# A change to a kernel

A Trainium2 kernel in raw Bass. Each change is traced through the code before it is run; then its result is given, and at the end why.

## The inputs

From the reference program:

~~~python
kernel_name = 'mk_decoder_preln_d1_seqx_r4_b667c4'
~~~

The reference program's inputs, by name, type and shape:

~~~text
x: float32 [4, 512, 256]
ctx_1024: float32 [4, 1601, 256]
L0_attn_Wz_f: float32 [256, 256]
L0_attn_bz_f: float32 [256]
L0_attn_Wh_f: float32 [256, 256]
L0_attn_bh_f: float32 [256]
L0_attn_Wz_b: float32 [256, 256]
L0_attn_bz_b: float32 [256]
L0_attn_Wh_b: float32 [256, 256]
L0_attn_bh_b: float32 [256]
L0_attn_W_out: float32 [512, 256]
L0_attn_b_out: float32 [256]
L0_xattn_Wq: float32 [256, 256]
L0_xattn_Wk: float32 [256, 256]
L0_xattn_Wv: float32 [256, 256]
L0_ffn_Wq: float32 [256, 512]
L0_ffn_bq: float32 [512]
L0_ffn_bn_gamma: float32 [64]
L0_ffn_bn_beta: float32 [64]
L0_ffn_sub_key0: float32 [32, 32]
L0_ffn_sub_key1: float32 [32, 32]
L0_ffn_expert_down: float32 [256, 256]
L0_ffn_expert_up: float32 [256, 256]
~~~

## The kernel

This version passes the check below. Parts that the changes do not touch are left out, as marked.

~~~python
import concourse.bass as bass
from concourse import mybir
from contextlib import ExitStack
F32 = mybir.dt.float32
F32R = mybir.dt.float32r
ALU = mybir.AluOpType
ACT = mybir.ActivationFunctionType
AX = mybir.AxisListType
P = 128
BATCH, SEQ, D = 4, 512, 256
TOKENS = BATCH * SEQ
TPB = SEQ // P
TILES = TOKENS // P
DC = D // P
CTX = 1601
CT = -(-CTX // P)
CLAST = CTX - (CT - 1) * P
CPAD = CTX + CTX % 2
PIECES = DC * -(-CTX // SEQ) + (CT - 1) // 2 + 1
# ... lines 20 to 22 left out
HEADS, QD = 8, 64
HALF = QD // 2
KEYS, TOPK, EXPERTS = 32, 4, 256
QC = HEADS * QD // P
ATT_SCALE = float(D) ** -0.5
class Stage:
# ... lines 29 to 34 left out
    def sem(self, name):
        return self.ctx.enter_context(self.nc.semaphore(f"{self.name}_{name}"))
def context_pieces(d, keep, b):
# ... lines 38 to 40 left out
    for k in range(DC):
        for a in range(0, CTX, SEQ):
            e = min(a + SEQ, CTX)
# ... lines 44 to 58 left out
def rstd_head(dve, link, var, ve):
    link(dve.tensor_scalar(ve, var, LN_EPS, None, ALU.add))
def rstd_tail(dve, link, ve, root, y, t, u, rstd):
    link(dve.reciprocal(y, root))
    link(dve.tensor_tensor(t, y, y, ALU.mult))
    link(dve.scalar_tensor_tensor(out=u, in0=t, scalar=-0.5, in1=ve, op0=ALU.mult, op1=ALU.mult))
    return dve.scalar_tensor_tensor(out=rstd, in0=u, scalar=1.5, in1=y, op0=ALU.add, op1=ALU.mult)
def stage_gru(nc, keep, d):
# ... lines 67 to 69 left out
    with ExitStack() as ctx:
        st = Stage(nc, ctx, "gru")
# ... lines 72 to 77 left out
        bias = st.sb("bias", [P, 4, DC])
# ... lines 79 to 85 left out
        xTh = st.sb("xTh", [P, 2, DC, SEQ], F32R)
        xTl = st.sb("xTl", [P, 2, DC, SEQ], F32R)
        z, c, sg, r, g = (st.sb(n, [P, 2, SEQ]) for n in ("z", "c", "sg", "r", "g"))
        hT = st.sb("hT", [P, 2, 2 * DC, SEQ])
        pT = st.ps("pT", [P, DC, SEQ])
        pP = st.ps("pP", [P, 4, SEQ])
# ... lines 92 to 94 left out
        ld_x = [st.sem(f"ld_x{b}") for b in range(BATCH)]
        ld_w, ld_wa, ld_small, ld_wout, ld_ctx = (st.sem(n) for n in ("ld_w", "ld_wa", "ld_small", "ld_wout", "ld_ctx"))
        dve_chain, ident_set, ident_ready = st.sem("dve_chain"), st.sem("ident_set"), st.sem("ident_ready")
        ve_ready, root_ready, nbias_ready = st.sem("ve_ready"), st.sem("root_ready"), st.sem("nbias_ready")
        wh_ready, wl_ready = st.sem("wh_ready"), st.sem("wl_ready")
        prep_mm, prep_hi, prep_lo = st.sem("prep_mm"), st.sem("prep_hi"), st.sem("prep_lo")
        xn_ready, xT_mm, xTh_ready, xTl_ready = (st.sem(n) for n in ("xn_ready", "xT_mm", "xTh_ready", "xTl_ready"))
        proj_mm, gates, relu_ready, g_ready, zg_ready, h_ready = (
            st.sem(n) for n in ("proj_mm", "gates", "relu_ready", "g_ready", "zg_ready", "h_ready"))
        ve2_ready, x0_mm, x0_high, x0_low, q0_mm, q0_high = (
            st.sem(n) for n in ("ve2_ready", "x0_mm", "x0_high", "x0_low", "q0_mm", "q0_high"))
        xb_ready, out_mm, x2_ready = st.sem("xb_ready"), st.sem("out_mm"), st.sem("x2_ready")
        ld_piece = [st.sem(f"ld_piece{n}") for n in range(RAW)]
        piece_hi, piece_lo, pad_set = st.sem("piece_hi"), st.sem("piece_lo"), st.sem("pad_set")
# ... lines 109 to 114 left out
        with nc.Block() as block:
# ... lines 116 to 126 left out
            def _(pool):
# ... lines 128 to 138 left out
                for b in range(BATCH):
                    for u in range(UNITS):
# ... lines 141 to 147 left out
                        pool.tensor_tensor(z[:, u % 2], z[:, u % 2], g[:, u % 2], ALU.mult).then_inc(zg_ready, 1)
                        if u == 1:
                            pool.wait_ge(xn_ready, b + 1)
                            xb = x_all[:, b * TPB:(b + 1) * TPB, :]
                            pool.tensor_tensor(xb, xb, bout[:].unsqueeze(1).broadcast_to([P, TPB, D]),
                                               ALU.add).then_inc(xb_ready, 1)
            @block.scalar
            def _(act):
                for m, n in enumerate(("Wz_f", "Wh_f", "Wz_b", "Wh_b")):
                    act.dma_start(w[:, m], d[n].rearrange("(k p) n -> p k n", p=P)).then_inc(ld_w, 16)
                act.dma_start(bias[:], d["gate_bias"]).then_inc(ld_small, 16)
# ... lines 159 to 183 left out
                for b in range(BATCH):
                    for u in range(UNITS):
# ... lines 186 to 194 left out
                        act.activation(z[:, u % 2], zp, ACT.Sigmoid,
                                       bias=bias[:, 2 * way, ch:ch + 1]).then_inc(gates, 1)
                        act.activation(c[:, u % 2], zp, ACT.Sigmoid, scale=-1.0,
                                       bias=nbias[:, 2 * way, ch:ch + 1]).then_inc(gates, 1)
# ... lines 199 to 201 left out
                        act.activation(sg[:, u % 2], pP[:, (2 * n + 1) % 4], ACT.Sigmoid,
                                       bias=bias[:, 2 * way + 1, ch:ch + 1]).then_inc(gates, 1)
# ... lines 204 to 214 left out
            def _(dve):
# ... lines 216 to 227 left out
                def normalise(b):
                    if b >= 2:
                        dve.wait_ge(xT_mm, b - 1)
                    for t in range(TPB):
                        i = b * TPB + t
                        last = dve.tensor_scalar(xn[:, b % 2, t], x_all[:, i], mv1[:, i, 0:1], rstd[:, i:i + 1],
                                                 ALU.subtract, ALU.mult)
# ... lines 235 to 244 left out
                for n, (a, e) in enumerate(groups):
# ... lines 246 to 248 left out
                    dve.tensor_scalar(ve[:, a:e], mv1[:, a:e, 1], LN_EPS, None, ALU.add).then_inc(ve_ready, 1)
# ... lines 250 to 256 left out
                dve.tensor_scalar(nbias[:], bias[:], -1.0, None, ALU.mult).then_inc(nbias_ready, 1)
# ... lines 258 to 262 left out
                def scan(b, u):
# ... lines 264 to 268 left out
                    keepg, add = c[:, u % 2], z[:, u % 2]
                    if u >= DC:
                        keepg, add = c[:, u % 2, ::-1], z[:, u % 2, ::-1]
                    dve.tensor_tensor_scan(hT[:, b % 2, u], keepg, add, 0.0, ALU.mult, ALU.add).then_inc(h_ready, 1)
                def residual(b):
                    dve.wait_ge(xb_ready, b + 1)
                    xb = x_all[:, b * TPB:(b + 1) * TPB, :]
                    if b < BATCH - 1:
                        for n in range(2):
                            dve.wait_ge(out_mm, TPB * b + 2 * (n + 1))
                            last = dve.tensor_tensor(xb[:, 2 * n:2 * n + 2], pO[:, n], xb[:, 2 * n:2 * n + 2], ALU.add)
                    else:
                        for t in range(TPB):
                            dve.wait_ge(out_mm, TPB * b + t + 1)
                            last = dve.tensor_tensor(xb[:, t], last_bank(t), xb[:, t], ALU.add)
# ... lines 284 to 287 left out
                for b in range(BATCH):
                    for u in range(UNITS):
# ... lines 290 to 292 left out
                        dve.tensor_scalar(r[:, u % 2], hp, bias[:, 2 * way + 1, ch:ch + 1], 0.0,
                                          ALU.add, ALU.max).then_inc(relu_ready, 1)
# ... lines 295 to 297 left out
                        dve.scalar_tensor_tensor(out=g[:, u % 2], in0=sg[:, u % 2], scalar=0.5, in1=r[:, u % 2],
                                                 op0=ALU.min, op1=ALU.add).then_inc(g_ready, 1)
# ... lines 300 to 305 left out
                        if u == 0 and b >= 2:
                            residual(b - 2)
                            if b == 2:
                                dve.tensor_scalar(ve[:, 0:TPB], mv2[:, 0:TPB, 1], LN_EPS, None, ALU.add)\
# ... lines 310 to 317 left out
                for t in range(TPB):
                    last = dve.tensor_scalar(xn[:, 0, t], x_all[:, t], mv2[:, t, 0:1], rstd[:, t:t + 1],
                                             ALU.subtract, ALU.mult)
# ... lines 321 to 402 left out
def stage_attention(nc, keep, d):
# ... lines 404 to 407 left out
    KB = -(-CPAD // SEQ)
    RING = 3
    GROUPS = [range(i, min(i + 4, CT)) for i in range(0, CT, 4)]
    NG = len(GROUPS)
# ... lines 412 to 435 left out
    with ExitStack() as ctx:
        st = Stage(nc, ctx, "att")
        ve, root, y0, t0, u0, rstd = (st.sb(n, [P, TILES]) for n in ("ve", "root", "y0", "t0", "u0", "rstd"))
        xn = st.sb("xn", [P, TPB, D])
        qT1 = [st.sb(n, [P, DC, SEQ], F32R) for n in ("qT1h", "qT1l")]
        qT = (qT0, qT1)
# ... lines 442 to 451 left out
        pS = st.ps("pS", [P, KB * SEQ])
        pA = st.ps("pA", [P, SEQ])
        pR = st.ps("pR", [P, RING, SEQ])
        dve_chain, root_ready, ve_ready, xn_ready = (st.sem(n) for n in ("dve_chain", "root_ready", "ve_ready", "xn_ready"))
        ld_piece = [st.sem(f"ld_piece{n}") for n in range(RAW)]
        piece_hi, piece_lo, pad_set = st.sem("piece_hi"), st.sem("piece_lo"), st.sem("pad_set")
        bank_full, bank_high, bank_free = st.sem("bank_full"), st.sem("bank_high"), st.sem("bank_free")
        score_mm, max_ready, exp_ready, rinv_ready = (st.sem(n) for n in ("score_mm", "max_ready", "exp_ready", "rinv_ready"))
        value_mm, val_ready, x3_ready = st.sem("value_mm"), st.sem("val_ready"), st.sem("x3_ready")
# ... lines 461 to 469 left out
        def half(it, which, n):
# ... lines 471 to 474 left out
            if kind == "Q":
                return qT[a % 2][which][:, i], bank
            if kind == "P":
                rows = CLAST if GROUPS[i][-1] == CT - 1 else P
                m = len(GROUPS[i])
                return pT[which][0:rows, GROUPS[i][0]:GROUPS[i][0] + m], \
                    bank[0:rows, 0:m * P].rearrange("p (t n) -> p t n", n=P)
            return vT[which][:, a % 2], bank[:, 0:DC * P].rearrange("p (t n) -> p t n", n=P)
        def wait_overwrite(eng, it):
            kind, a, i = it
            if kind == "X" and a >= 2:
                eng.wait_ge(bank_full, place[("Q", a - 1, DC - 1)] + 1)
            elif kind == "Q" and a >= 2:
                eng.wait_ge(score_mm, KB * TPB * (a - 1))
            elif kind == "P" and a >= 1:
                eng.wait_ge(value_mm, NG * (a - 1) + i + 1)
            elif kind == "V" and a >= 2:
                eng.wait_ge(bank_full, place[("O", a - 2, 0)] + 1)
        with nc.Block() as block:
# ... lines 494 to 512 left out
            def _(act):
# ... lines 514 to 521 left out
                def values(g):
# ... lines 523 to 526 left out
                    act.activation(val[:, g % 2], pA[:, 0:D], ACT.Copy, scale=rinv[:, g % 2:g % 2 + 1])\
                        .then_inc(val_ready, 1)
                for g in range(TILES + 2):
                    if 0 <= g - 2 < TILES:
                        values(g - 2)
                    for it in SLOTS[g]:
                        if it[0] == "E":
# ... lines 534 to 537 left out
                            act.activation(prob[:, g % 2], pS[:, 0:CTX], ACT.Exp, bias=nmax[:, g % 2:g % 2 + 1],
                                           scale=ATT_SCALE, accum_out=rowsum[:, g % 2:g % 2 + 1]).then_inc(exp_ready, 1)
                        elif it[0] not in "AO":
# ... lines 541 to 553 left out
            def _(dve):
# ... lines 555 to 562 left out
                def normalise(b):
                    if b >= 2:
                        dve.wait_ge(bank_full, place[("X", b - 1, DC - 1)] + 1)
                    for t in range(TPB):
                        i = (b % BATCH) * TPB + t
                        mv = mv2 if b < BATCH else mv3
                        last = dve.tensor_scalar(xn[:, t], x_all[:, i], mv[:, i, 0:1], rstd[:, i:i + 1],
                                                 ALU.subtract, ALU.mult)
# ... lines 571 to 577 left out
                def output(g):
                    n = place[("O", g, 0)]
                    dve.wait_ge(bank_full, n + 1)
                    dve.tensor_tensor(x_all[:, g], pR[:, n % RING, 0:D], x_all[:, g], ALU.add).then_inc(bank_free, 1)
# ... lines 582 to 584 left out
                def row_max(g):
                    h = g % 2
                    for j in range(KB):
                        dve.wait_ge(score_mm, KB * g + j + 1)
                        last = dve.tensor_reduce(mx[:, h, j:j + 1], pS[:, j * SEQ:min((j + 1) * SEQ, CTX)], AX.X, ALU.max)
                    link(last)
                    link(dve.tensor_reduce(tmax[:, h:h + 1], mx[:, h], AX.X, ALU.max))
                    dve.tensor_scalar(nmax[:, h:h + 1], tmax[:, h:h + 1], -ATT_SCALE, None, ALU.mult).then_inc(max_ready, 1)
# ... lines 593 to 598 left out
                dve.tensor_scalar(ve[:, TPB:], mv2[:, TPB:, 1], LN_EPS, None, ALU.add).then_inc(ve_ready, 1)
                for g in range(TILES + 2):
# ... lines 601 to 608 left out
                    for it in SLOTS[g]:
                        if it[0] == "O":
                            output(it[1])
                        elif it[0] not in "AE":
# ... lines 613 to 618 left out
                    if g == TPB + 1:
                        dve.wait_ge(x3_ready, TPB)
                        dve.tensor_scalar(ve[:, 0:TPB], mv3[:, 0:TPB, 1], LN_EPS, None, ALU.add).then_inc(ve_ready, 1)
# ... lines 622 to 626 left out
            def _(pe):
                def scores(g):
                    b, t = g // TPB, g % TPB
                    if b >= 1:
                        pe.wait_ge(bank_free, place[("Q", b, DC - 1)] + 1)
                    if b >= 1 and t == 0:
                        pe.wait_ge(piece_lo, PIECES * b)
                        pe.wait_ge(pad_set, 2)
                    if g >= 1:
                        pe.wait_ge(exp_ready, g)
                    for j in range(KB):
                        a, e = j * SEQ, min((j + 1) * SEQ, CPAD)
                        split_products(pe, pS[:, a:e], [
                            (tuple(q[:, k, t * P:(t + 1) * P] for q in qT[b % 2]),
                             (cTh[b % 2][:, k, a:e], cTl[b % 2][:, k, a:e])) for k in range(DC)]).then_inc(score_mm, 1)
                def item(it):
                    kind, a, i = it
                    if kind == "A":
# ... lines 645 to 647 left out
                        for kt in GROUPS[i]:
# ... lines 649 to 664 left out
                    elif kind == "Q":
# ... lines 666 to 669 left out
                    elif kind == "P":
                        pe.wait_ge(exp_ready, a + 1)
                        for m, kt in enumerate(GROUPS[i]):
# ... lines 673 to 675 left out
                    elif kind == "V":
# ... lines 677 to 684 left out
                for g in range(TILES + 2):
                    if g < TILES:
                        scores(g)
# ... lines 688 to 690 left out
def stage_ffn(nc, keep, d):
    x_all, ident, mv3 = keep["x"], keep["ident"], keep["mv3"]
    wqh, wql = keep["wqh"], keep["wql"]
    PER = 2
    GROUPS = TILES // PER
    HALVES = 2 * HEADS
# ... lines 697 to 699 left out
    COLS = PER * P
    WEIGH, SUM = 5, 3
    PB = 3
    QS = BATCH * QC
    ES = BATCH * DC
    with ExitStack() as ctx:
        st = Stage(nc, ctx, "ffn")
# ... lines 707 to 709 left out
        bq = st.sb("bq", [P, QC])
# ... lines 711 to 718 left out
        xTs = [keep["xT0"]] + [[st.sb(f"xT{b}{n}", [P, DC, SEQ], F32R) for n in "hl"] for b in range(1, BATCH)]
        qT = st.sb("qT", [P, QC, TOKENS])
        gT = st.sb("gT", [P, DC, TOKENS])
        stats = st.sb("stats", [P, QS, 6])
        mv, avg = st.sb("mv", [P, 2]), st.sb("avg", [P, 2])
        nmean, diff, bve, broot, by, bt, bu, brstd = (
            st.sb(n, [P, 1]) for n in ("nmean", "diff", "bve", "broot", "by", "bt", "bu", "brstd"))
        bn = st.sb("bn", [P, 2])
        sq = st.sb("sq", [P, QC, COLS])
        n2, nroot, ny, nt, nu, ninv = (st.sb(n, [P, 2, PER * HALVES]) for n in ("n2", "nroot", "ny", "nt", "nu", "ninv"))
        s = st.sb("s", [P, 2, PER, HALVES, ROW])
        picked = st.sb("picked", [P, PER, HALVES, ROW])
        top = st.sb("top", [P, 2, PER, HALVES, 2 * TOPK])
        e = st.sb("e", [P, 2, PER, HALVES, KEYS])
        etop = st.sb("etop", [P, 2, PER, HALVES, TOPK])
        total = st.sb("total", [P, PER, HEADS, 2])
        inv = st.sb("inv", [P, PER, HEADS, 2])
        both = st.sb("both", [P, PER * HEADS])
        raw1 = st.sb("raw1", [P, PER * HEADS, FIRSTS])
        sum1, rest, restn = (st.sb(n, [P, PER, HEADS]) for n in ("sum1", "rest", "restn"))
        first = st.sb("first", [P, 2, PER, HEADS, FIRSTS])
        second = st.sb("second", [P, 2, PER, HEADS, KEYS])
        clamped = st.sb("clamped", [P, 2, PER])
# ... lines 742 to 744 left out
        pT = pW = st.ps("pT", [P, DC, SEQ])
        pO = st.ps("pO", [P, 2, SEQ])
        pS = st.ps("pS", [P, 2, SEQ])
        pK = pN = st.ps("pK", [P, SEQ])
        pB = st.ps("pB", [P, SEQ])
        def query_bank(n):
            return pO[:, n % 4] if n % 4 < 2 else pS[:, n % 4 - 2]
        def expert_bank(m):
            return pO[:, m % 4] if m % 4 < 2 else pT[:, m % 4 - 2]
        ld_down, ld_small, ld_key, ld_up = st.sem("ld_down"), st.sem("ld_small"), st.sem("ld_key"), st.sem("ld_up")
        zeroed, pair_ready, const_ready, dve_chain = (st.sem(n) for n in ("zeroed", "pair_ready", "const_ready", "dve_chain"))
        ve_ready, root_ready, down_high, down_low = (st.sem(n) for n in ("ve_ready", "root_ready", "down_high", "down_low"))
        keyn_ready, key_mm, key_ready = st.sem("keyn_ready"), st.sem("key_mm"), st.sem("key_ready")
        xn_ready, xT_mm, xTh_ready, xTl_ready = (st.sem(n) for n in ("xn_ready", "xT_mm", "xTh_ready", "xTl_ready"))
# ... lines 759 to 766 stand in the diff
            st.sem(n) for n in ("weights_ready", "prod_ready", "prod_done", "weight_mm", "h_ready", "out_mm"))
# ... lines 768 to 775 stand in the diff
            return eng.tensor_tensor(prod[:, i % PB, a:b].rearrange("p h (i j) -> p h i j", j=KEYS),
                                     first[:, n % 2, t, a:b].unsqueeze(3).broadcast_to(shape),
                                     second[:, n % 2, t, a:b].unsqueeze(2).broadcast_to(shape), ALU.mult)
        with nc.Block() as block:
            @block.sync
            def _(sp):
                sp.dma_start(bq[:], d["fbq"]).then_inc(ld_small, 16)
                sp.dma_start(affine[:], d["bn"]).then_inc(ld_small, 16)
                sp.dma_start(down[:], d["downT"].rearrange("(k p) n -> p k n", p=P)).then_inc(ld_down, 16)
                sp.wait_ge(zeroed, 1)
                for h in range(2):
                    for half in range(2):
                        q = (2 * h + half) * HALF
# ... lines 789 to 795 left out
            @block.gpsimd
            def _(pool):
                pool.memset(key[:], 0.0).then_inc(zeroed, 1)
                pool.memset(pair[:], 0.0).then_inc(pair_ready, 1)
                pool.memset(group_of[:], 0.0).then_inc(const_ready, 1)
                for n, off in enumerate((0, QD, -QD)):
                    pool.wait_ge(pair_ready, n + 1)
                    pool.affine_select(out=pair[:], in_=pair[:], compare_op=ALU.not_equal, fill=0.5, base=off,
                                       pattern=[[-1, P]], channel_multiplier=1).then_inc(pair_ready, 1)
                pool.wait_ge(const_ready, 1)
                pool.wait_ge(pair_ready, 4)
                for q in range(4):
# ... lines 808 to 813 stand in the diff
                for i in range(TILES):
                    n, t = i // PER, i % PER
                    if t == 0:
                        for j in range(max(i - ADD, 0), i - ADD + PER):
                            add_output(j)
                    pool.wait_ge(weights_ready, n + 1)
                    if i >= PB:
                        pool.wait_ge(weight_mm, i - PB + 1)
                    if i < LASTS:
                        outer(pool, i, 0, HEADS // 2).then_inc(prod_ready, 1)
                        pool.wait_ge(prod_ready, i + 1)
                        last = prod[:, i % PB, 0, EXPERTS - 1:EXPERTS]
                        pool.tensor_tensor(last, last, clamped[:, n % 2, t:t + 1], ALU.add).then_inc(prod_done, 1)
# ... lines 827 to 832 left out
            def _(act):
# ... lines 834 to 841 left out
                for b in range(BATCH):
                    for j in range(QC):
                        n = b * QC + j
                        act.wait_ge(query_mm, n + 1)
                        act.activation(qT[:, j, b * SEQ:(b + 1) * SEQ], query_bank(n), ACT.Identity,
                                       bias=bq[:, j:j + 1]).then_inc(query_read, 1)
                        if j == 1 and b + 1 < BATCH:
                            high(b + 1)
                    if b == 0:
                        act.wait_ge(ve_ready, 2)
                        act.activation(kroot[:], k2[:], ACT.Sqrt).then_inc(root_ready, 1)
                        act.wait_ge(ld_down, 16)
                        act.activation(dnh[:], down[:], ACT.Copy).then_inc(down_high, 1)
                act.wait_ge(ve_ready, 3)
                act.activation(broot[:], bve[:], ACT.Sqrt).then_inc(root_ready, 1)
# ... lines 857 to 868 stand in the diff
                    act.wait_ge(n2_ready, n + 1)
                    act.activation(nroot[:, n % 2], n2[:, n % 2], ACT.Sqrt).then_inc(nroot_ready, 1)
                def exponentials(i):
                    n, t = i // PER, i % PER
                    act.wait_ge(s_ready, i + 1)
                    if n >= 2:
                        act.wait_ge(weights_ready, n - 1)
                    act.activation(e[:, n % 2, t], s[:, n % 2, t, :, 0:KEYS], ACT.Exp).then_inc(e_ready, 1)
                def read_output(i):
                    act.wait_ge(out_mm, i + 1)
# ... lines 879 to 895 stand in the diff
                        if i - WEIGH - 1 >= 0:
# ... lines 897 to 904 stand in the diff
            def _(dve):
                chained = [0]
                def note(ins):
                    ins.then_inc(dve_chain, 1)
                    chained[0] += 1
                    return chained[0]
                def need(count):
                    dve.wait_ge(dve_chain, count)
                def link(ins):
                    need(note(ins))
                def normalise(b):
                    if b >= 3:
                        dve.wait_ge(xT_mm, b - 2)
                    for t in range(TPB):
                        i = b * TPB + t
                        last = dve.tensor_scalar(xn[:, b % 2, t], x_all[:, i], mv3[:, i, 0:1], rstd[:, i:i + 1],
                                                 ALU.subtract, ALU.mult)
# ... lines 922 to 927 left out
                dve.tensor_scalar(ve[:, TPB:], mv3[:, TPB:, 1], LN_EPS, None, ALU.add).then_inc(ve_ready, 1)
# ... lines 929 to 932 left out
                link(dve.tensor_tensor(keysq[:], key[:], key[:], ALU.mult))
                link(dve.tensor_reduce(ku[:], keysq[:], AX.X, ALU.add))
                dve.tensor_scalar(k2[:], ku[:], NORM_EPS ** 2, None, ALU.max).then_inc(ve_ready, 1)
                for b in range(BATCH):
                    for j in range(QC):
                        n = b * QC + j
                        dve.wait_ge(query_read, n + 1)
                        last = dve.bn_stats(stats[:, n], qT[:, j, b * SEQ:(b + 1) * SEQ])
# ... lines 941 to 944 left out
                    if b == 0:
# ... lines 946 to 948 left out
                        dve.tensor_scalar(keyn[:], key[:], kinv[:], None, ALU.mult).then_inc(keyn_ready, 1)
# ... lines 950 to 955 left out
                dve.bn_aggr(mv[:], stats[:]).then_inc(mv_ready, 1)
                dve.wait_ge(avg_mm, 1)
                dve.tensor_scalar(avg[:, 1:2], pB[:, 1:2], BN_EPS, None, ALU.add)
                dve.tensor_scalar(nmean[:], pB[:, 0:1], -1.0, None, ALU.mult)
                link(dve.tensor_tensor(diff[:], mv[:, 0:1], pB[:, 0:1], ALU.subtract))
                dve.tensor_scalar(bve[:], diff[:], diff[:], avg[:, 1:2], ALU.mult, ALU.add).then_inc(ve_ready, 1)
                dve.wait_ge(ve_ready, 3)
                dve.wait_ge(root_ready, 3)
                link(rstd_tail(dve, link, bve[:], broot[:], by[:], bt[:], bu[:], brstd[:]))
                link(dve.tensor_tensor(bn[:, 0:1], affine[:, 0:1], brstd[:], ALU.mult))
                dve.tensor_scalar(bn[:, 1:2], bn[:, 0:1], nmean[:], affine[:, 1:2], ALU.mult, ALU.add).then_inc(bn_ready, 1)
                dve.wait_ge(bn_ready, 1)
# ... lines 968 to 974 stand in the diff
                        .then_inc(n2_ready, 1)
                def inverse_norm_steps(n):
                    h = n % 2
                    yy, t, u = ny[:, h], nt[:, h], nu[:, h]
                    dve.wait_ge(nroot_ready, n + 1)
                    a = note(dve.reciprocal(yy, nroot[:, h]))
                    yield
                    need(a)
                    a = note(dve.tensor_tensor(t, yy, yy, ALU.mult))
                    yield
                    need(a)
                    a = note(dve.scalar_tensor_tensor(out=u, in0=t, scalar=-0.5, in1=n2[:, h], op0=ALU.mult,
                                                      op1=ALU.mult))
                    yield
                    need(a)
# ... lines 990 to 996 stand in the diff
                    need(norms_at[n])
                    if n >= 2:
                        dve.wait_ge(e_ready, PER * (n - 1))
                    scale = ninv[:, h, t * HALVES:(t + 1) * HALVES].unsqueeze(2).broadcast_to([P, HALVES, KEYS])
                    dve.tensor_tensor(s[:, h, t, :, 0:KEYS], pS[:, i % 2].rearrange("p (g k) -> p g k", k=KEYS),
                                      scale, ALU.mult).then_inc(s_ready, 1)
                    between()
                    dve.wait_ge(s_ready, i + 1)
                    if n >= 2:
                        dve.wait_ge(etop_ready, n - 1)
                    for g in range(HALVES):
                        last = dve.max(top[:, h, t, g], s[:, h, t, g])
                    last.then_inc(top_ready, 1)
                    dve.wait_ge(top_ready, i + 1)
# ... lines 1011 to 1017 stand in the diff
                    ex = e[:, h].rearrange("p t (h s) k -> p (t h) s k", s=2)
                    dve.wait_ge(etop_ready, n + 1)
                    sums = note(dve.tensor_reduce(total[:].rearrange("p t h s -> p (t h s)"),
                                                  etop[:, h].rearrange("p t g k -> p (t g) k"), AX.X, ALU.add))
                    dve.wait_ge(e_ready, PER * (n + 1))
                    need(picked_at[PER * n + PER - 1])
                    own = note(dve.scalar_tensor_tensor(out=raw1[:], in0=mark[:, :, 0, 0:FIRSTS], scalar=ABOVE / 2,
                                                        in1=ex[:, :, 0, 0:FIRSTS], op0=ALU.is_gt, op1=ALU.mult))
                    need(sums)
                    inverse = note(dve.reciprocal(inv[:], total[:]))
                    if n >= 2:
                        dve.wait_ge(prod_done, 2 * PER * (n - 1))
                    dve.scalar_tensor_tensor(out=second[:, h].rearrange("p t h k -> p (t h) k"),
                                             in0=mark[:, :, 1, 0:KEYS], scalar=ABOVE / 2, in1=ex[:, :, 1],
                                             op0=ALU.is_gt, op1=ALU.mult)
                    need(own)
                    owned = note(dve.tensor_reduce(sum1[:].rearrange("p t h -> p (t h)"), raw1[:], AX.X, ALU.add))
                    need(inverse)
                    product = note(dve.tensor_tensor(both[:].rearrange("p (t h) -> p t h", t=PER), inv[:, :, :, 0],
                                                     inv[:, :, :, 1], ALU.mult))
# ... lines 1038 to 1042 left out
                    left = note(dve.tensor_tensor(restn[:], rest[:], inv[:, :, :, 0], ALU.mult))
                    next(norm_step)
                    need(left)
                    dve.tensor_reduce(clamped[:, h], restn[:], AX.X, ALU.add)
                    need(product)
                    dve.tensor_tensor(first[:, h].rearrange("p t h i -> p (t h) i"), raw1[:],
                                      both[:].unsqueeze(2).broadcast_to([P, PER * HEADS, FIRSTS]),
                                      ALU.mult).then_inc(weights_ready, 1)
                    next(norm_step)
                def shared_products(i):
                    n, t = i // PER, i % PER
                    dve.wait_ge(weights_ready, n + 1)
                    dve.wait_ge(weight_mm, i - PB + 1)
                    a = note(outer(dve, i, 0, 1))
                    outer(dve, i, 1, SHARE)
                    last = prod[:, i % PB, 0, EXPERTS - 1:EXPERTS]
                    need(a)
                    dve.tensor_tensor(last, last, clamped[:, n % 2, t:t + 1], ALU.add).then_inc(prod_done, 1)
                def weigh(i):
                    dve.wait_ge(weight_mm, i + 1)
                    if i >= 2:
                        dve.wait_ge(out_mm, i - 1)
                    dve.tensor_tensor(hT[:, i % 2], pW[:, i % 2, 0:DC * P].rearrange("p (c n) -> p c n", n=P),
                                      gT[:, :, i * P:(i + 1) * P], ALU.mult).then_inc(h_ready, 1)
                def output(i):
                    dve.wait_ge(out_mm, i + 1)
                    dve.wait_ge(y_ready, i)
                    dve.tensor_tensor(x_all[:, i], pO[:, i % 2, 0:D], x_all[:, i], ALU.add).then_inc(y_ready, 1)
                norms_at, picked_at = [], []
                normed(0)
                normed(1)
                squares(0)
                for _ in inverse_norm_steps(0):
                    pass
# ... lines 1077 to 1094 stand in the diff
                def transposes(b):
                    pe.wait_ge(xn_ready, b)
                    if b >= 2:
                        pe.wait_ge(xTl_ready, b - 1)
                    for k in range(DC):
                        for t in range(TPB):
                            last = pe.transpose(pT[:, k, t * P:(t + 1) * P], xn[:, b % 2, t, k * P:(k + 1) * P],
                                                ident[:])
                    last.then_inc(xT_mm, 1)
                def expert_product(m):
                    b, c = m // DC, m % DC
                    if m < 2:
                        pe.wait_ge(query_read, QS - 3 + m)
                    elif m < 4:
                        pe.wait_ge(xTl_ready, BATCH - 1)
                    else:
                        pe.wait_ge(gelu_ready, m - 3)
                    split_products(pe, expert_bank(m), [
                        ((dnh[:, k, c * P:(c + 1) * P], dnl[:, k, c * P:(c + 1) * P]), (xTs[b][0][:, k], xTs[b][1][:, k]))
                        for k in range(DC)]).then_inc(expert_mm, 1)
                def norms(n):
                    pe.wait_ge(sq_ready, n + 1)
                    if n >= 1:
                        pe.wait_ge(n2_ready, n)
                    for t in range(PER):
                        for c in range(QC):
                            a = t * HALVES + 4 * c
# ... lines 1122 to 1128 stand in the diff
                        last = pe.matmul(pS[:, i % 2, c * P:(c + 1) * P], qT[:, c, i * P:(i + 1) * P], keyT[:],
                                         start=True, stop=True)
                    last.then_inc(score_mm, 1)
                def sum_heads(i):
                    if i >= 2:
                        pe.wait_ge(h_ready, i - 1)
                    pe.wait_ge(prod_done, 2 * (i + 1))
                    for c in range(DC):
                        for h in range(HEADS):
                            last = pe.matmul(pW[:, i % 2, c * P:(c + 1) * P], prod[:, i % PB, h, c * P:(c + 1) * P],
                                             ident[:], start=(h == 0), stop=(h == HEADS - 1))
                    last.then_inc(weight_mm, 1)
                def mix(i):
                    pe.wait_ge(h_ready, i + 1)
                    if i >= 2:
                        if i - 2 < POOL_ADDS:
                            pe.wait_ge(out_read, i - 1)
                        else:
                            pe.wait_ge(y_ready, i - 1)
                    for c in range(DC):
                        last = pe.matmul(pO[:, i % 2, 0:D], hT[:, i % 2, c], up[:, c], start=(c == 0), stop=(c == DC - 1))
                    last.then_inc(out_mm, 1)
                for b in range(BATCH):
                    if b >= 1:
                        pe.wait_ge(xTl_ready, b)
                    for j in range(QC):
                        n = b * QC + j
# ... lines 1156 to 1165 left out
                pe.wait_ge(down_low, 1)
                expert_product(0)
                pe.wait_ge(pair_ready, 4)
                pe.wait_ge(mv_ready, 1)
                pe.matmul(pB[:, 0:2], pair[:], mv[:], start=True, stop=True).then_inc(avg_mm, 1)
                for m in range(1, 3):
                    expert_product(m)
                pe.wait_ge(const_ready, 6)
                pe.wait_ge(key_ready, 1)
                pe.wait_ge(query_read, QS)
                scores(0)
                norms(0)
# ... lines 1178 to 1197 stand in the diff
        keep = {"x": st.sb("x", [P, TILES, D]), "ident": st.sb("ident", [P, P]), "mv2": st.sb("mv2", [P, TILES, 2]),
                "mv3": st.sb("mv3", [P, TILES, 2])}
        for n in ("Mh", "Ml", "WvTh", "WvTl"):
            keep[n] = st.sb(n, [P, DC, D], F32R)
        for n in ("wqh", "wql"):
            keep[n] = st.sb(n, [P, DC, QC * P], F32R)
        keep["xT0"] = [st.sb(n, [P, DC, SEQ], F32R) for n in ("xT0h", "xT0l")]
        with ExitStack() as inner:
            att = Stage(nc, inner, "context")
            keep["raw"] = att.sb("raw", [P, RAW, SEQ])
            keep["qT0"] = [att.sb(n, [P, DC, SEQ], F32R) for n in ("qT0h", "qT0l")]
            def halves(i):
# ... lines 1210 to 1232 left out
def layout(np, i):
    def by_feature(v):
        return v.reshape(-1, P).T
    a = {"x": i["x"], "ctx": i["ctx_1024"], "ctxT": i["ctx_1024"].transpose(0, 2, 1),
# ... lines 1237 to 1241 left out
         "bn": np.stack([np.concatenate([i["L0_ffn_bn_gamma"]] * 2), np.concatenate([i["L0_ffn_bn_beta"]] * 2)], 1),
# ... lines 1243 to 1246 left out
def kernel(**inputs):
# ... lines 1248 to 1254 left out
    d["out"] = nc.dram_tensor("out", (BATCH, SEQ, D), F32, kind="ExternalOutput").ap()
# ... lines 1256 to 1258 left out
~~~

## The check

Each version is built for the chip and then run in the instruction-level simulator with its race detector on. The run must end, and the outputs must be finite and agree with the reference within bounds. A version can fail by a data race, a semaphore race, a deadlock, NaN or inf, wrong values, a read of memory that it has not written, or a refusal by the build. The simulator fills memory that was never written with NaN and refuses most reads of bytes that still belong to an earlier tile.

## Change 1, to the kernel above

~~~diff
--- before.py
+++ after.py
@@ -759,8 +759,9 @@
         query_mm, query_read, expert_mm, gelu_ready = (
             st.sem(n) for n in ("query_mm", "query_read", "expert_mm", "gelu_ready"))
         mv_ready, avg_mm, bn_ready = st.sem("mv_ready"), st.sem("avg_mm"), st.sem("bn_ready")
-        sq_ready, q_ready, norm_mm, n2_ready, nroot_ready = (
-            st.sem(n) for n in ("sq_ready", "q_ready", "norm_mm", "n2_ready", "nroot_ready"))
+        sq_ready, norm_mm, n2_ready, nroot_ready = (
+            st.sem(n) for n in ("sq_ready", "norm_mm", "n2_ready", "nroot_ready"))
+        q_ready_dve, q_ready_pool, q_ready_act = (st.sem(n) for n in ("q_ready_dve", "q_ready_pool", "q_ready_act"))
         score_mm, s_ready, top_ready, e_ready, etop_ready = (
             st.sem(n) for n in ("score_mm", "s_ready", "top_ready", "e_ready", "etop_ready"))
         weights_ready, prod_ready, prod_done, weight_mm, h_ready, out_mm = (
@@ -768,8 +769,17 @@
         out_read, y_ready, stored = st.sem("out_read"), st.sem("y_ready"), st.sem("stored")
         ADD = WEIGH + 2
         POOL_ADDS = TILES - WEIGH
+        FIRST_POOL, FIRST_ACT = 2, 4
+        LAG = TILES - WEIGH + 1
         LASTS = TILES - PER
         SHARE = 5
+        def wait_query(eng, n, chunks):
+            if n < FIRST_POOL:
+                eng.wait_ge(q_ready_dve, QC * n + chunks)
+            elif n < FIRST_ACT:
+                eng.wait_ge(q_ready_pool, QC * (n - FIRST_POOL) + chunks)
+            else:
+                eng.wait_ge(q_ready_act, QC * (n - FIRST_ACT) + chunks)
         def outer(eng, i, a, b):
             n, t = i // PER, i % PER
             shape = [P, b - a, FIRSTS, KEYS]
@@ -808,6 +818,11 @@
                     pool.memset(group_of[q * HALF:(q + 1) * HALF, q:q + 1], 1.0).then_inc(const_ready, 1)
                 pool.wait_ge(const_ready, 5)
                 pool.memset(s[:, :, :, :, KEYS:ROW], ABOVE).then_inc(const_ready, 1)
+                pool.wait_ge(bn_ready, 1)
+                for n in range(FIRST_POOL, FIRST_ACT):
+                    for c in range(QC):
+                        q = qT[:, c, n * COLS:(n + 1) * COLS]
+                        pool.tensor_scalar(q, q, bn[:, 0:1], bn[:, 1:2], ALU.mult, ALU.add).then_inc(q_ready_pool, 1)
                 def add_output(i):
                     pool.wait_ge(out_read, i + 1)
                     pool.tensor_tensor(x_all[:, i], y[:, i % 2], x_all[:, i], ALU.add).then_inc(y_ready, 1)
@@ -857,12 +872,13 @@
                 def normed(n):
                     for c in range(QC):
                         q = qT[:, c, n * COLS:(n + 1) * COLS]
-                        act.activation(q, q, ACT.Identity, scale=bn[:, 0:1], bias=bn[:, 1:2]).then_inc(q_ready, 1)
+                        act.activation(q, q, ACT.Identity, scale=bn[:, 0:1], bias=bn[:, 1:2])\
+                            .then_inc(q_ready_act, 1)
                 def squared(n):
                     if n >= 1:
                         act.wait_ge(norm_mm, n)
                     for c in range(QC):
-                        act.wait_ge(q_ready, QC * n + c + 1)
+                        wait_query(act, n, c + 1)
                         last = act.activation(sq[:, c], qT[:, c, n * COLS:(n + 1) * COLS], ACT.Square)
                     last.then_inc(sq_ready, 1)
                 def norm_root(n):
@@ -879,17 +895,16 @@
                     if i >= 2:
                         act.wait_ge(y_ready, i - 1)
                     act.activation(y[:, i % 2], pO[:, i % 2, 0:D], ACT.Copy).then_inc(out_read, 1)
-                squared(0)
-                norm_root(0)
-                squared(1)
-                for m in range(ES):
-                    b, c = m // DC, m % DC
-                    act.wait_ge(expert_mm, m + 1)
-                    act.activation(gT[:, c, b * SEQ:(b + 1) * SEQ], expert_bank(m), ACT.Gelu).then_inc(gelu_ready, 1)
+                for n in range(2):
+                    squared(n)
+                    norm_root(n)
+                squared(2)
                 for n in range(GROUPS):
                     if n >= 1 and n + 1 < GROUPS:
-                        normed(n + 1)
-                        squared(n + 1)
+                        if n + 1 >= FIRST_ACT:
+                            normed(n + 1)
+                        if n + 1 > 2:
+                            squared(n + 1)
                     for t in range(PER):
                         i = PER * n + t
                         exponentials(i)
@@ -897,8 +912,14 @@
                             read_output(i - WEIGH - 1)
                     act.wait_ge(top_ready, PER * (n + 1))
                     act.activation(etop[:, n % 2], top[:, n % 2, :, :, TOPK:], ACT.Exp).then_inc(etop_ready, 1)
-                    if n + 1 < GROUPS:
+                    if n >= 1 and n + 1 < GROUPS:
                         norm_root(n + 1)
+                    if n == 0:
+                        for m in range(ES):
+                            b, c = m // DC, m % DC
+                            act.wait_ge(expert_mm, m + 1)
+                            act.activation(gT[:, c, b * SEQ:(b + 1) * SEQ], expert_bank(m), ACT.Gelu)\
+                                .then_inc(gelu_ready, 1)
                 for i in range(TILES - WEIGH - 1, POOL_ADDS):
                     read_output(i)
             @block.vector
@@ -968,7 +989,7 @@
                 def normed(n):
                     for c in range(QC):
                         q = qT[:, c, n * COLS:(n + 1) * COLS]
-                        dve.tensor_scalar(q, q, bn[:, 0:1], bn[:, 1:2], ALU.mult, ALU.add).then_inc(q_ready, 1)
+                        dve.tensor_scalar(q, q, bn[:, 0:1], bn[:, 1:2], ALU.mult, ALU.add).then_inc(q_ready_dve, 1)
                 def squares(n):
                     dve.wait_ge(norm_mm, n + 1)
                     dve.tensor_scalar(n2[:, n % 2], pN[:, 0:PER * HALVES], NORM_EPS ** 2, None, ALU.max)\
@@ -990,7 +1011,7 @@
                     norms_at.append(note(dve.scalar_tensor_tensor(out=ninv[:, h], in0=u, scalar=1.5, in1=yy,
                                                                   op0=ALU.add, op1=ALU.mult)))
                     yield
-                def top_scores(i, between, after):
+                def top_scores(i, between):
                     n, t = i // PER, i % PER
                     h = n % 2
                     dve.wait_ge(score_mm, i + 1)
@@ -1011,7 +1032,6 @@
                     for g in range(HALVES):
                         last = dve.match_replace(picked[:, t, g], top[:, h, t, g], s[:, h, t, g], ABOVE)
                     picked_at.append(note(last))
-                    after()
                 def weights(n, norm_step):
                     h = n % 2
                     mark = picked[:].rearrange("p t (h s) k -> p (t h) s k", s=2)
@@ -1077,18 +1097,19 @@
                 dve.wait_ge(const_ready, 6)
                 for i in range(TILES):
                     n, t = i // PER, i % PER
-                    top_scores(i, lambda: weigh(i - WEIGH) if i >= WEIGH else None, lambda: None)
+                    top_scores(i, lambda: weigh(i - WEIGH) if i >= WEIGH else squares(1) if i == 0 else None)
+                    if i == TILES - 1:
+                        weigh(i - WEIGH + 1)
                     if t == PER - 1:
-                        if n + 1 < GROUPS:
+                        if 1 <= n and n + 1 < GROUPS:
                             squares(n + 1)
                         weights(n, inverse_norm_steps(n + 1) if n + 1 < GROUPS else iter(range(PER * 2)))
-                for i in range(TILES - WEIGH, TILES):
+                for i in range(TILES - WEIGH + 1, TILES):
+                    if i - LAG < PER:
+                        shared_products(LASTS + i - LAG)
+                    weigh(i)
                     if i - 1 >= POOL_ADDS:
                         output(i - 1)
-                    if i == TILES - WEIGH:
-                        shared_products(LASTS)
-                        shared_products(LASTS + 1)
-                    weigh(i)
                 output(TILES - 1)
             @block.tensor
             def _(pe):
@@ -1122,7 +1143,7 @@
                             last = pe.matmul(pN[:, a:a + 4], sq[:, c, t * P:(t + 1) * P], group_of[:], start=True, stop=True)
                     last.then_inc(norm_mm, 1)
                 def scores(i):
-                    pe.wait_ge(q_ready, QC * (i // PER + 1))
+                    wait_query(pe, i // PER, QC)
                     if i >= 2:
                         pe.wait_ge(s_ready, i - 1)
                     for c in range(QC):
@@ -1178,20 +1199,29 @@
                 scores(1)
                 expert_product(3)
                 norms(1)
+                scores(2)
+                norms(2)
+                scores(3)
                 for m in range(4, ES):
                     expert_product(m)
                 pe.wait_ge(gelu_ready, ES)
                 pe.wait_ge(ld_up, 16)
-                for i in range(TILES + WEIGH + 1):
+                for i in range(TILES):
                     n, t = i // PER, i % PER
-                    if t == 0 and 1 <= n and n + 1 < GROUPS:
+                    if t == 0 and 2 <= n and n + 1 < GROUPS:
                         norms(n + 1)
-                    if 1 <= i and i + 1 < TILES:
+                    if 3 <= i and i + 1 < TILES:
                         scores(i + 1)
-                    if 0 <= i - WEIGH - 1 < TILES:
+                    if 0 <= i - WEIGH - 1:
                         mix(i - WEIGH - 1)
-                    if 0 <= i - SUM < TILES:
+                    if 0 <= i - SUM:
                         sum_heads(i - SUM)
+                mix(TILES - WEIGH - 1)
+                for i in range(TILES - SUM, TILES):
+                    mix(i - 2)
+                    sum_heads(i)
+                mix(TILES - 2)
+                mix(TILES - 1)
 def program(nc, d, upto="all"):
     with ExitStack() as ctx:
         st = Stage(nc, ctx, "keep")
~~~

### Trace

1. The hunks in order.
   - Semaphores: `q_ready` is split into `q_ready_dve`, `q_ready_pool`, `q_ready_act`.
   - `FIRST_POOL, FIRST_ACT = 2, 4`, `LAG = TILES - WEIGH + 1` = 12 and `wait_query` are added.
   - Pool: normalises qT groups 2 and 3 after `bn_ready`.
   - ACT: `normed` increments `q_ready_act`; `squared` uses `wait_query`; the prologue squares groups 0, 1, 2; Gelu moves to after group 0's `etop`.
   - DVE: `normed` uses `q_ready_dve`; `after` is dropped; `squares(1)` goes into `between` at i=0; the tail is reordered.
   - PE: `scores` uses `wait_query`; `scores(2)`, `norms(2)`, `scores(3)` are hoisted; the main loop and tail are rewritten.

2. Constants: TILES=16, PER=2, GROUPS=8, QC=4, ES=8, WEIGH=5, SUM=3, PB=3, LASTS=14, POOL_ADDS=11, ADD=7.

3. Query counts. DVE runs `normed(0)`, `normed(1)`: 8 increments. Pool makes 8. ACT's `normed(n + 1)` runs for n+1 = 4..7: 16. `wait_query` asks n=1: dve 8; n=2: pool 4; n=3: pool 8; n=4: act 4; n=7: act 16. Each semaphore now has one incrementing engine, so no wait can be met by another engine's chunk. Pool's `tensor_scalar` has SBUF operands only, with [P,1] scalars, and `bn` is covered by `bn_ready`. The qT write by ACT is ordered through DVE: `bn_stats` waited on `query_read`, and `bn_ready` follows on the same queue after `bn_aggr`, which must see the stats. This closes.

4. Does ACT's `normed(4)` still know `bn` is ready? It runs after `squared(0)`, which waits `q_ready_dve`, incremented by DVE after its own `wait_ge(bn_ready, 1)`. That closes it.

5. ACT prologue: `squared(0)`; `norm_root(0)` waits `n2_ready`>=1; `squared(1)` waits `norm_mm`>=1; `norm_root(1)` waits `n2_ready`>=2; `squared(2)` waits `norm_mm`>=2. Then n=0: `exponentials(0)` waits `s_ready`>=1. Is there a cycle? `n2_ready`=2 comes from DVE's `squares(1)` in `between` of `top_scores(0)`, after `s_ready` 1 is issued. That needs `score_mm` 1, `norms_at[0]` and `norm_mm` 2.

6. PE order: `expert_product(0)`, avg, products 1 and 2, `scores(0)`, `norms(0)`, `scores(1)`, product 3, `norms(1)`, `scores(2)`, `norms(2)`, `scores(3)`, products 4..7. `norms(1)` waits `sq_ready`>=2 and `n2_ready`>=1. ACT's `squared(1)` needs only `norm_mm` 1. So `norms(1)` runs. Products 0..3 need no Gelu. `scores(2)` waits pool 4 and `s_ready`>=1, which DVE gives. `norms(2)` waits `sq_ready`>=3 (after `norm_root(1)`) and `n2_ready`>=2, from `between`. `scores(3)` waits `s_ready`>=2, from `top_scores(1)`. Product 4 waits `gelu_ready`>=1.

7. Gelu runs after n=0's `etop`: `top_ready`>=2 from `top_scores(1)`, which needs `score_mm` 2. `expert_mm` 1..4 precede on PE. Products 4..7 then alternate with Gelu. DVE meanwhile runs `weights(0, inverse_norm_steps(1))`: `nroot_ready`>=2 came from the ACT prologue, `etop_ready`>=1 precedes Gelu, `e_ready`>=2 precedes it. No cycle.

8. Banks. `expert_bank(m)` uses pO and pT; product m=4 overwrites pO[0] after `gelu_ready` 1. pS is used by `scores` only, after `query_bank` reads (`query_read` QS). `scores(2)` rewrites pS[0] after `s_ready` 1. pN: `norms(2)` after `n2_ready` 2. `sq`: `squared(2)` after `norm_mm` 2. pW shares pT; `sum_heads(0)` follows PE's `wait_ge(gelu_ready, ES)`. The pO write by `mix` follows the same wait. No bank meets two engines here.

9. Does a halved ring get overrun: `n2[:, n % 2]`? `squares(2)` writes slot 0 at DVE i=3, before `weights(1)`. ACT read of slot 0 ended by `nroot_ready` 1, which DVE awaited. `nroot` slot 0: `norm_root(2)` waits `n2_ready`>=3; DVE's `reciprocal` of slot 0 precedes `squares(2)` and was awaited by `need(a)`. `ninv` slot 1 is written in `weights(0)`, before `top_scores(2)` reads it through `need(norms_at[1])`.

   The generator has four yields; are all consumed? `weights` calls `next(norm_step)`; two calls are printed, the rest are in left-out lines, and `weights` is otherwise unchanged.

10. Main loop, ACT. n=1: n+1=2: neither `normed` nor `squared`; then after `etop`, `norm_root(2)`, waiting `n2_ready` 3. DVE issues `squares(2)` after `top_scores(3)`, with `norm_mm` 3 from the hoisted `norms(2)`. n=2: `squared(3)` waits `norm_mm`>=3, pool 8. PE `norms(3)` at i=4 waits `sq_ready` 4 and `n2_ready` 3. `norms(n+1)` on PE runs n=2..6, giving 3..7: complete.

11. PE main loop. `scores(i+1)` for i=3..14 gives 4..15; with 0..3 hoisted, sixteen. At i=3: `scores(4)` waits pool 4, `s_ready`>=3; then `sum_heads(0)` waits `prod_done`>=2. In earlier code `scores(3)` was at i=2; order still advances. `scores(4)` needs `s_ready` 3 from `top_scores(2)`, which needs `score_mm` 3, hoisted, and `norms_at[1]`. Good. `norms(3)` at i=4 comes after `sum_heads(0)`, needing `weights(0)` and both halves of prod 0. No dependence on group 3's norm.

12. Middle trip: DVE `top_scores(5)` calls `weigh(0)` waiting `weight_mm` 1 (PE i=3). i=10: `weigh(5)` waits `weight_mm` 6 and `out_mm` 4. PE `sum_heads(5)` is at i=8, `mix(3)` at i=9. `scores(10)` is issued at PE i=9, before `mix(3)`. PE i=9 `mix(3)` waits `h_ready` 4 (DVE i=8). `sum_heads(6)` at i=9 waits `h_ready` 5 (DVE i=9), needing `s_ready` 10, `score_mm` 10 from PE i=8. Fine. PE `scores(i+1)` waits `s_ready` i, the DVE trip i-1, consistent. `norms(6)` at i=10 waits `sq_ready` 7 from ACT n=5 start, after ACT `etop` n=4 and `norm_root(5)`: DVE i=9 at the latest, which is past.

13. `read_output(i-6)` on ACT waits `out_mm` i-5; at i=10, `out_mm` 5 is `mix(4)`, PE i=10. ACT `exponentials(10)` precedes it. `mix(4)` waits `h_ready` 5 and `out_read` 3. Pool's `y_ready` for `read_output(4)`: >=3, from `add_output(2)`. Pool at i=8: j = 1..2, with `weights_ready` afterwards; i=10: j=3,4 need `out_read` 5. Those adds precede prod 10 and are not needed earlier than i=10. This closes.

14. Last trips. DVE i=15: `top_scores(15)` with `weigh(10)` inside, waiting `weight_mm` 11 (PE i=13) and `out_mm` 9 (`mix(8)`, PE i=14). `mix(8)` waits `h_ready` 9, `out_read` 7: available. PE i=14 also runs `scores(15)` first. Then the new `weigh(11)`: `weight_mm` 12 from `sum_heads(11)` at PE i=14, waiting `h_ready` 10 and `prod_done` 24; `out_mm` 10 from `mix(9)` at PE i=15, waiting `h_ready` 10 and `out_read` 8. `prod_done` for tile 11 needs `weights(5)`. `read_output(7)` is at ACT i=13. Satisfied before `weights(7)`.

15. DVE tail, i=12..15. i=12: `shared_products(14)`: `weights_ready` 8, `weight_mm` 12; `weigh(12)`: `weight_mm` 13 (`sum_heads(12)`, PE i=15, waits `h_ready` 11), `out_mm` 11. PE tail: `mix(10)` gives `out_mm` 11, waiting `h_ready` 11 and `out_read` 9. Then i=13: `mix(11)`, `sum_heads(13)`; 14: `mix(12)`, `sum_heads(14)`; 15: `mix(13)`, `sum_heads(15)`; `mix(14)`, `mix(15)`: mixes 0..15 each once, since the loop ends at `mix(9)`.

16. `mix(11)` waits `h_ready` 12, `out_read` 10. `read_output(9)` runs on ACT at i=15, needing `out_mm` 10; `y_ready` 8 from `add_output(7)` at Pool i=14. `sum_heads(13)` waits `prod_done` 28 and `h_ready` 12. `mix(12)` waits `h_ready` 13, `out_read` 11: `read_output(10)` in ACT's tail, `out_mm` 11, `y_ready` 9 from Pool i=14 or 16's j set. Pool adds are unchanged. DVE i=13: `shared_products(15)` waits `weight_mm` 13; `weigh(13)` waits `weight_mm` 14, `out_mm` 12; `output(12)` waits `out_mm` 13, `y_ready` 12.

17. Is `output(11)` reached? At i=12, `output(11)`: `out_mm` 12 and `y_ready` 11. Good. `mix(13)` waits `y_ready` 12 from `output(11)`; `mix(14)` 13; `mix(15)` 14 from `output(13)` at DVE i=14. `weigh(14)` needs `weight_mm` 15: `sum_heads(14)` waits `h_ready` 13 and `prod_done` 30; the shared prod 14 and Pool's or another engine's half are both issued. `weigh(15)` needs `out_mm` 14 and `weight_mm` 16: `sum_heads(15)` waits `h_ready` 14, after `mix(13)` with `h_ready` 14. All met.

18. `prod_done` mixing: Pool's i=14,15 halves are left out in part; both engines increment as before. Could `prod_done` 30 be met by Pool's prod 15 instead of DVE's prod 14? Pool's tile 15 requires `weight_mm` 13, and DVE's prod 14 may be pending then: total 28 + Pool 14 + Pool 15 = 30 without DVE's prod 14. In the old code DVE issued both shares in order but the same Pool lead existed. Does the new order delay it? DVE's prod 14 is issued before `weigh(12)`, but `weight_mm` 13 does not depend on `weigh(12)`; it depends on `h_ready` 11. However PE's wait for 30 follows `mix(12)`, needing `h_ready` 13, and `weigh(12)` follows `shared_products(14)` on DVE's strict FIFO. The final `tensor_tensor` completes ahead in that queue, while a count of 30 without it would need its increment to lag `weigh(12)`'s. For the wait of 32 all increments are needed. This closes.

19. Forecast: every count and bank traced is satisfied. The riskiest new access is Pool's in-place rewrite of qT groups 2 and 3, closed by `bn_ready` before and `q_ready_pool` after. The residual doubt is `prod_done` 30 and the left-out Pool tail lines. A pass is expected.

Verdict before the run: it passes the check (chance of passing: 77 in 100).

### Result

The version passed the check.

## Why change 1 passed

A near version failed with a semaphore race:

~~~text
SemaphoreRace: Activation (I-4492) waits for semaphore $194 ffn_q_ready >= 1, which can be met by DVE (I-4810) (incremented it to 1) and also by Pool (I-4322) (incremented it to 9), Pool (I-4323) (incremented it to 10), Pool (I-4324) (incremented it to 11), Pool (I-4325) (incremented it to 12), Pool (I-4326) (incremented it to 13), Pool (I-4327) (incremented it to 14), Pool (I-4328) (incremented it to 15), Pool (I-4329) (incremented it to 16): on hardware the wait may pass after either.
~~~

From that version to this one (the hunks that bear on the fault; one other is left out):

~~~diff
--- before.py
+++ after.py
@@ -760,6 +760,7 @@
             st.sem(n) for n in ("query_mm", "query_read", "expert_mm", "gelu_ready"))
         mv_ready, avg_mm, bn_ready = st.sem("mv_ready"), st.sem("avg_mm"), st.sem("bn_ready")
-        sq_ready, q_ready, norm_mm, n2_ready, nroot_ready = (
-            st.sem(n) for n in ("sq_ready", "q_ready", "norm_mm", "n2_ready", "nroot_ready"))
+        sq_ready, norm_mm, n2_ready, nroot_ready = (
+            st.sem(n) for n in ("sq_ready", "norm_mm", "n2_ready", "nroot_ready"))
+        q_ready_dve, q_ready_pool, q_ready_act = (st.sem(n) for n in ("q_ready_dve", "q_ready_pool", "q_ready_act"))
         score_mm, s_ready, top_ready, e_ready, etop_ready = (
             st.sem(n) for n in ("score_mm", "s_ready", "top_ready", "e_ready", "etop_ready"))
@@ -769,8 +770,15 @@
         ADD = WEIGH + 2
         POOL_ADDS = TILES - WEIGH
-        FIRST_ACT = 4
+        FIRST_POOL, FIRST_ACT = 2, 4
         LAG = TILES - WEIGH + 1
         LASTS = TILES - PER
         SHARE = 5
+        def wait_query(eng, n, chunks):
+            if n < FIRST_POOL:
+                eng.wait_ge(q_ready_dve, QC * n + chunks)
+            elif n < FIRST_ACT:
+                eng.wait_ge(q_ready_pool, QC * (n - FIRST_POOL) + chunks)
+            else:
+                eng.wait_ge(q_ready_act, QC * (n - FIRST_ACT) + chunks)
         def outer(eng, i, a, b):
             n, t = i // PER, i % PER
@@ -812,8 +820,8 @@
                 pool.memset(s[:, :, :, :, KEYS:ROW], ABOVE).then_inc(const_ready, 1)
                 pool.wait_ge(bn_ready, 1)
-                for n in range(2, FIRST_ACT):
+                for n in range(FIRST_POOL, FIRST_ACT):
                     for c in range(QC):
                         q = qT[:, c, n * COLS:(n + 1) * COLS]
-                        pool.tensor_scalar(q, q, bn[:, 0:1], bn[:, 1:2], ALU.mult, ALU.add).then_inc(q_ready, 1)
+                        pool.tensor_scalar(q, q, bn[:, 0:1], bn[:, 1:2], ALU.mult, ALU.add).then_inc(q_ready_pool, 1)
                 def add_output(i):
                     pool.wait_ge(out_read, i + 1)
@@ -865,10 +873,11 @@
                     for c in range(QC):
                         q = qT[:, c, n * COLS:(n + 1) * COLS]
-                        act.activation(q, q, ACT.Identity, scale=bn[:, 0:1], bias=bn[:, 1:2]).then_inc(q_ready, 1)
+                        act.activation(q, q, ACT.Identity, scale=bn[:, 0:1], bias=bn[:, 1:2])\
+                            .then_inc(q_ready_act, 1)
                 def squared(n):
                     if n >= 1:
                         act.wait_ge(norm_mm, n)
                     for c in range(QC):
-                        act.wait_ge(q_ready, QC * n + c + 1)
+                        wait_query(act, n, c + 1)
                         last = act.activation(sq[:, c], qT[:, c, n * COLS:(n + 1) * COLS], ACT.Square)
                     last.then_inc(sq_ready, 1)
@@ -981,5 +990,5 @@
                     for c in range(QC):
                         q = qT[:, c, n * COLS:(n + 1) * COLS]
-                        dve.tensor_scalar(q, q, bn[:, 0:1], bn[:, 1:2], ALU.mult, ALU.add).then_inc(q_ready, 1)
+                        dve.tensor_scalar(q, q, bn[:, 0:1], bn[:, 1:2], ALU.mult, ALU.add).then_inc(q_ready_dve, 1)
                 def squares(n):
                     dve.wait_ge(norm_mm, n + 1)
@@ -1136,5 +1144,5 @@
                     last.then_inc(norm_mm, 1)
                 def scores(i):
-                    pe.wait_ge(q_ready, QC * (i // PER + 1))
+                    wait_query(pe, i // PER, QC)
                     if i >= 2:
                         pe.wait_ge(s_ready, i - 1)
~~~

The riskiest spot is the count that announces a normalised piece of `qT`. After `bn_ready`, DVE runs `normed(0)` and `normed(1)` (8 increments), while Pool, behind only its own `pool.wait_ge(bn_ready, 1)`, normalises groups 2 and 3 (8 more). Nothing orders the two engines.

In the near version both increment `q_ready`, and the ACT wait for `q_ready` >= 1 in `squared(0)` means "DVE's first piece". The message names that wait (I-4492), DVE I-4810 and Pool I-4322 to I-4329: a Pool increment could meet it, and `Square` could then read group 0 before DVE normalised it. The rule comes from the message: a wait must not be satisfiable by increments it does not mean.

Here `wait_query` picks the semaphore by group: `q_ready_dve` for n < 2, `q_ready_pool` for 2 and 3, `q_ready_act` from 4. Each has one incrementing engine, so a count of k means that engine's first k pieces.

The starting kernel also had two engines, DVE and ACT, on one `q_ready`. There the first ACT increment, in `normed(2)`, came after `squared(1)` had waited for all 8 from DVE on the same queue; that order protected it. Pool had no such order. A chip run is not run.

The trace in hindsight. The forecast was right. Step 3 decided it: one incrementing engine per semaphore, with counts 8, 8 and 16, which recount correctly.

False: step 6, "`scores(2)` waits pool 4". `wait_query(pe, i // PER, QC)` has i // PER = 1 for i = 2, so it waits `q_ready_dve` >= 8; `scores(4)` is the first of the `scores` calls to wait on `q_ready_pool`, after ACT's `squared(2)`. The same step's "needs only `norm_mm` 1" leaves out the waits of `squared(1)` on `q_ready_dve`, 5 to 8.

Step 9 rested partly on left-out lines of `weights`, and step 18 on the left-out end of the Pool loop. Step 16's "Pool i=14 or 16's j set" was a guess; by the printed range, i = 14 gives j = 7 and 8. The pass settles the doubt about `prod_done` 30 for the simulator only.

To carry over. When part of a producer's work moves to another engine, check whether the new engine's increments on a shared counter are ordered after each wait that does not count them, or after the old engine's increments that the wait counts. If they are ordered after neither, a low-count wait can be met by the wrong producer, and a semaphore per engine closes it.
